# A change to a kernel

A Trainium2 kernel in raw Bass. Each change is traced through the code before it is run; then its result is given, and at the end why.

## The inputs

From the reference program:

~~~python
kernel_name = 'mk_decoder_postln_d2_seqx_r8_8e0897'
~~~

The reference program's inputs, by name, type and shape:

~~~text
x: float32 [4, 256, 256]
ctx_512: float32 [4, 512, 64]
L0_attn_Wq: float32 [256, 256]
L0_attn_Wk: float32 [256, 256]
L0_attn_Wv: float32 [256, 256]
L0_attn_Wo: float32 [256, 256]
L0_xattn_Wq: float32 [2048, 256]
L0_xattn_w_kc_q: float32 [16, 128, 192]
L0_xattn_w_kc_kv: float32 [16, 128, 64]
L0_xattn_W_qr: float32 [16, 192, 64]
L0_xattn_W_kr: float32 [16, 64, 64]
L0_xattn_Wo: float32 [256, 2048]
L0_ffn_gate_w: float32 [8, 256]
L0_ffn_w13: float32 [8, 512, 256]
L0_ffn_w2: float32 [8, 256, 256]
L0_ffn_sw1: float32 [256, 256]
L0_ffn_sw2: float32 [256, 256]
L0_ffn_sw3: float32 [256, 256]
L0_ffn_expert_bias: float32 [8]
L1_attn_w_qkv: float32 [768, 256]
L1_attn_q_norm_w: float32 [256]
L1_attn_k_norm_w: float32 [256]
L1_attn_w_o: float32 [256, 256]
L1_xattn_Wq: float32 [2048, 256]
L1_xattn_w_kc_q: float32 [16, 128, 192]
L1_xattn_w_kc_kv: float32 [16, 128, 64]
L1_xattn_W_qr: float32 [16, 192, 64]
L1_xattn_W_kr: float32 [16, 64, 64]
L1_xattn_Wo: float32 [256, 2048]
L1_ffn_gate_w: float32 [32, 256]
L1_ffn_Wg: float32 [32, 256, 96]
L1_ffn_Wu: float32 [32, 256, 96]
L1_ffn_Wd: float32 [32, 96, 256]
L1_ffn_cWg: float32 [16, 256, 128]
L1_ffn_cWu: float32 [16, 256, 128]
L1_ffn_cWd: float32 [16, 128, 256]
~~~

## The kernel

This version passes the check below. Parts that the changes do not touch are left out, as marked.

~~~python
from contextlib import ExitStack
import numpy as np
import concourse.bass as bass
from concourse import mybir
F32 = mybir.dt.float32
F32R = mybir.dt.float32r
BF16 = mybir.dt.bfloat16
I32 = mybir.dt.int32
U32 = mybir.dt.uint32
ALU = mybir.AluOpType
ACT = mybir.ActivationFunctionType
AX = mybir.AxisListType
# ... lines 13 to 26 left out
CAP = B * S
DUMMY = E1 * CAP // P
# ... lines 29 to 35 left out
def program(nc, a, out):
    ctx = ExitStack()
    with ctx:
        rounded_buffers = {}
        def rat(kb, n):
            if (kb, n) not in rounded_buffers:
                with nc.sbuf_tensor(f"below_rounded{len(rounded_buffers)}", [P, int(kb * 256)], F32), \
                        nc.sbuf_tensor(f"rounded_at_{int(kb * 1024)}_{n}", [P, n], F32R) as t:
                    rounded_buffers[kb, n] = t[:, :]
            return rounded_buffers[kb, n]
        with nc.sbuf_tensor("mem", [P, 53120], F32) as mem:
            pass
        ps = [ctx.enter_context(nc.psum_tensor(f"ps{i}", [P, 512], F32)) for i in range(8)]
        def sem(name):
            return ctx.enter_context(nc.semaphore(name))
        def at(kb, n, dt=F32, pattern=None, **k):
            words = n if dt != BF16 else n // 2
            v = mem[:, int(kb * 256):int(kb * 256) + words]
            v = v if dt == F32 else v.bitcast(dt)
            return v.rearrange(pattern, **k) if pattern else v
# ... lines 56 to 62 left out
        KH, KL = ([rat(kb + 2 * b, L) for b in range(B)] for kb in (32, 192))
        QS = [rat(40 + 2 * h, B * S // 2) for h in range(H)]
        PW = at(72, NPAIR * D, pattern="p (g n) -> p g n", g=NPAIR)
        PR = [at(kb, L) for kb in (80, 82, 84, 86, 200, 202)]
        SB = [[1, 2, 7], [0, 1, 2, 7]]
        CT = [at(kb, NPAIR * B * S, pattern="p (g s) -> p g s", g=NPAIR) for kb in (136, 136)]
# ... lines 69 to 136 left out
        vT = at(56, DC * B * S, pattern="p (c s) -> p c s", c=DC)
        oT0 = at(64, DC * B * S, pattern="p (c s) -> p c s", c=DC)
        A0 = [at(80 + 2 * i, DC * D, pattern="p (m f) -> p m f", m=DC) for i in range(2)]
        AT0 = [at(84 + 2 * i, DC * D, pattern="p (c e) -> p c e", c=DC) for i in range(2)]
        a0nm, a0sum, a0rec = (col(2 * B).rearrange("p (b m) -> p b m", m=2) for _ in range(3))
        SC0 = float(1.0 / np.sqrt(8))
        wq_0 = at(128, H * D, pattern="p (h d) -> p h d", h=H)
        kcqa_0 = at(144, H * K, pattern="p (h k) -> p h k", h=H)
        kcqb_0 = at(152, H * K, pattern="p (h k) -> p h k", h=H)
        wqr_0 = at(160, NPAIR * DQ, pattern="p (g q) -> p g q", g=NPAIR)
        wkr_0 = at(166, NPAIR * DK, pattern="p (g d) -> p g d", g=NPAIR)
        kckv_0 = at(168, H * DK, pattern="p (h d) -> p h d", h=H)
        wo_0 = at(40, H * D, pattern="p (h n) -> p h n", h=H)
        NW = at(180, DC * H * DK, pattern="p (c n) -> p c n", c=DC)
        T1a = at(88, H * DK, pattern="p (h d) -> p h d", h=H)
        T1b = at(92, H * DK, pattern="p (h d) -> p h d", h=H)
        T2 = at(96, H * DK, pattern="p (h d) -> p h d", h=H)
        T2T = at(80, NPAIR * K, pattern="p (g k) -> p g k", g=NPAIR)
        NWT = at(56, NPAIR * D, pattern="p (g n) -> p g n", g=NPAIR)
        kvraw = at(192, B * KC * DK, pattern="p (n d) -> p n d", d=DK)
# ... lines 157 to 167 stand in the diff
        mrow = at(40, 2 * E0 * B * S, BF16, "p (m s) -> p m s", m=2 * E0)
        q8 = at(72, 2 * NT * D, BF16, "p (s t d) -> p s t d", s=4, t=4)
        qT8 = at(94, 2 * DC * B * S, BF16, "p (s c t) -> p s c t", s=4, c=DC)
        shT = at(86, 2 * B * S, pattern="p (m s) -> p m s", m=2)
        QM = [at(160 + 16 * i, E0 * DC * 512, BF16, "p (e c s) -> p e c s", e=E0, c=DC) for i in range(2)]
        HM = [at(kb, E0 * DC * 512, BF16, "p (e c s) -> p e c s", e=E0, c=DC) for kb in (136, 160, 176, 104)]
        sw2T = at(192, 2 * D, pattern="p (c n) -> p c n", c=2)
        sw1T = at(200, DC * HID, pattern="p (c n) -> p c n", c=DC)
        sw3T = at(202, DC * HID, pattern="p (c n) -> p c n", c=DC)
        sg0 = [at(194, 512), at(196, 512)]
        sh0 = [at(194 + i, D) for i in range(4)]
        gate0, gate1 = col(DC * E0).rearrange("p (c e) -> p c e", c=DC), col(DC * E1).rearrange("p (c e) -> p c e", c=DC)
        iota, bias0 = col(E1), col(E0)
        blkP = [col(16) for _ in range(2)]
        limita = [col(3 * 16).rearrange("p (v b) -> p v b", v=3) for _ in range(2)]
        limitw = [ps[0][:, 48 * i:48 * i + 48].rearrange("p (v b) -> p v b", v=3) for i in range(2)]
        limit_of = col(3)
        score0, choice0 = (col(NT * E0).rearrange("p (t e) -> p t e", e=E0) for _ in range(2))
        max0 = col(NT * 8).rearrange("p (t e) -> p t e", e=8)
        idx0 = col(NT * 8).bitcast(U32).rearrange("p (t e) -> p t e", e=8)
# ... lines 188 to 194 left out
        wo1 = [at(kb, 2 * D, pattern="p (c n) -> p c n", c=2) for kb in (134, 202)]
# ... lines 196 to 198 left out
        SQ, SK = ([rat(kb + 8 * i, 4 * D) for i in range(2)] for kb in (144, 148))
        qS, kS = ([rat(kb + 8 * b, 8 * S).rearrange("p (c s) -> p c s", c=8) for b in range(B)] for kb in (40, 72))
        V1 = [rat(104 + 2 * t, 2 * D).rearrange("p (h v d) -> p h v d", h=NH1, v=2) for t in range(NT)]
        junk, rb = at(138, 512), at(136, 512)
        qh, ra, qk1 = ([at(kb + 2 * i, 512) for i in range(2)] for kb in (120, 124, 140))
        pr1 = [at(120 + 2 * i, 512) for i in range(5)]
        PTh, PTl = ([rat(kb, 512) for kb in kbs] for kbs in ((130, 132, 136), (138, 140, 142)))
# ... lines 206 to 220 left out
        slots = nc.dram_tensor("slots", ((DUMMY + 1) * P, ROW), F32).ap()
# ... lines 222 to 230 left out
        sg1, ab1 = (at(kb, 2 * 256, pattern="p (i n) -> p i n", i=2) for kb in (35, 37))
# ... lines 232 to 236 left out
        lg1, score1, rw1, rank1 = (at(kb, NT * E1, pattern="p (t e) -> p t e", e=E1) for kb in (47, 48, 49, 60))
        hot1, prod1 = (at(kb, NT * K1 * E1, pattern="p (t j e) -> p t j e", j=K1, e=E1) for kb in (50, 54))
# ... lines 239 to 247 left out
        R = [at(kb, NT * D, pattern="p (t d) -> p t d", t=NT) for kb in (48, 56)]
# ... lines 249 to 267 left out
        def _(sp):
# ... lines 269 to 275 left out
            load(sp, "kv", kvraw, a["kv"])
            load(sp, "kv", kvtab, a["kvtab"])
            load(sp, "a0o", wo0, a["a0_wo"])
            for dst, name in ((wqr_0, "x0_wqr"), (wkr_0, "x0_wkr"), (kcqa_0, "x0_kcqa"),
                              (kcqb_0[0:64], "x0_kcqb"), (wq_0, "x0_wq")):
                load(sp, "x0fold", dst, a[name])
            load(sp, "x0proj", kckv_0, a["x0_kckv"])
            load(sp, "route", gate0, a["f0_gate"])
            load(sp, "route", gate1, a["f1_gate"])
            load(sp, "route", iota, a["iota"])
            load(sp, "route", bias0, a["f0_bias"])
            load(sp, "route", cst, a["f1_cst"])
            for k in range(NW8):
                if k >= 3:
                    sp.wait_ge(q_c, k - 2)
                if k == 4:
                    sp.wait_ge(a0_s, B)
                    load(sp, "x0proj", wo_0, a["x0_wo"])
                if k == EARLY8:
                    sp.wait_ge(ld["route"], 80)
                    sp.dma_start(blocks_of(sums[0])[:, NT:NT + 1, :], empty_row[:, 0:D].unsqueeze(1)).then_inc(s_fill, 16)
# ... lines 297 to 303 stand in the diff
            load(sp, "sw", sw3T, a["f0_sw3"])
            load(sp, "sw", sw2T, a["f0_sw2"])
            load(sp, "a1n", nw1, a["a1_norm"])
            sp.wait_ge(f_wt_ev, NW8 // 2)
            sp.wait_ge(f_wt, NW8 // 2)
            sp.wait_ge(f_up, 4)
            load(sp, "a1tab", rope1, a["a1_rope"])
            load(sp, "a1tab", mask1, a["a1_mask"])
            load(sp, "a1w", wqkv, a["a1_wqkv"])
            for i in range(2):
                load(sp, "a1w", wo1[i], a["a1_wo"][:, 2 * i:2 * i + 2, :])
            sp.wait_ge(o_ready, 3 * NT)
            for dst, name in ((kckv_1, "x1_kckv"), (wo_1, "x1_wo")):
                load(sp, "x1proj", dst, a[name])
            sp.wait_ge(a1_qp, NT)
            for dst, name in ((wqr_1, "x1_wqr"), (wkr_1, "x1_wkr")):
                load(sp, "x1fold", dst, a[name])
            sp.wait_ge(o_ready, 4 * NT)
            for dst, name in ((wq_1, "x1_wq"), (kcq_1, "x1_kcq")):
                load(sp, "x1q", dst, a[name])
            load(sp, "x1tab", qtab, a["x1_tab"])
# ... lines 325 to 338 left out
            for i in range(TILES):
# ... lines 340 to 343 left out
                row = sp.value_load(where[0:1, 2, i:i + 1], min_val=0, max_val=DUMMY * P)
# ... lines 345 to 355 left out
        def _(pe):
# ... lines 357 to 359 left out
            def output_and_layernorm(n, product, router=None):
# ... lines 361 to 365 left out
                        pe.wait_ge(xT_ready, g - 1)
                    for c in range(DC):
                        mm = pe.transpose(ps[4 + t % 2][:, c * P:(c + 1) * P], X[:, t, c * P:(c + 1) * P], ident)
                    mm.then_inc(xTp_ready, 1)
                def logits(t):
                    dst, gate, done, per = router
                    pe.wait_ge(xT_ready, NT * n + t + 1)
                    if t == 0:
                        pe.wait_ge(ld["route"], 80)
                    for c in range(DC):
                        mm = pe.matmul(dst(t), XT[:, c, t * P:(t + 1) * P], gate[:, c, :],
                                       start=c == 0, stop=c == DC - 1)
                    if (t + 1) % per == 0:
                        mm.then_inc(done, 1)
                for t in range(NT):
                    g = NT * n + t
                    if g >= 2:
                        pe.wait_ge(y_added, g - 1)
                    product(t, ps[2 + t % 2][:, 0:D]).then_inc(o_ready, 1)
                    if t >= 2 and not last:
                        transposes(t - 2)
# ... lines 387 to 394 stand in the diff
                    for t in range(NT - 2, NT + 1):
                        if t < NT:
                            transposes(t)
                        if router:
                            logits(t - 1)
            def channel_attention():
                pe.wait_ge(ld["xT"], 16)
                pe.wait_ge(ld["a0qk"], 16)
                for t in range(NT):
                    if t >= 2:
                        pe.wait_ge(a0_qk_ev, t - 1)
                    for c in range(DC):
                        mm = pe.matmul(ps[t % 2][:, :], XT[:, c, t * P:(t + 1) * P], wqk[:, c, :],
                                       start=c == 0, stop=c == DC - 1)
                    mm.then_inc(a0_qk, 1)
                pe.wait_ge(ld["a0v"], 16)
                for k in range(4):
                    m, h = k // 2, k % 2
                    if k >= 2:
                        pe.wait_ge(a0_v_ev, k - 1)
# ... lines 415 to 532 left out
                    k = half * NPAIR + p
                    if p >= 3:
                        pe.wait_ge(x_qlo, k - 2)
                    elif half == 1:
                        pe.wait_ge(x_exp, UNITS // 2)
                    for c in range(DC):
                        mm = pe.matmul(ps[SB[0][k % 3]][:, :], NW[:, c, p * P:(p + 1) * P],
                                       XT[:, c, half * 512:(half + 1) * 512], start=c == 0, stop=c == DC - 1)
                    mm.then_inc(x_q, 1)
            def turned_probs_wait(lay, j, eng=pe):
                if lay == 0:
                    eng.wait_ge(x_tev_a, j + 1)
                elif j % 2:
                    eng.wait_ge(x_tev_d, j // 2 + 1)
                else:
                    eng.wait_ge(x_tev_a, UNITS + j // 2 + 1)
            def cross_attention(lay, first, end):
                u0, g0 = UNITS * lay, UNITS // 4 * lay
                for i in range(first, end + 8):
                    if i < end:
                        if i % (UNITS // 2) == 0:
# ... lines 554 to 560 stand in the diff
                        b, p = g // NPAIR, g % NPAIR
                        sb = SB[lay]
                        if i >= len(sb):
                            pe.wait_ge(x_exp, u0 + i + 1 - len(sb))
                        q = QS[2 * p + hh][:, (b % 2) * S + qt * P:(b % 2) * S + (qt + 1) * P]
                        pe.matmul(ps[sb[i % len(sb)]][:, :], q, KH[b], start=True, stop=False)
                        pe.matmul(ps[sb[i % len(sb)]][:, :], q, KL[b], start=False, stop=True).then_inc(x_s, 1)
                    j = i - 4
                    if first <= j < end:
                        pe.wait_ge(x_nrm, u0 + j + 1)
                        if j >= 2:
                            turned_probs_wait(lay, j - 2)
                        for k in range(KC):
                            mm = pe.transpose(ps[3 + j % 2][:, k * P:(k + 1) * P], PR[j % 6][:, k * P:(k + 1) * P], ident)
                        mm.then_inc(x_t, 1)
                    g = i // 4 - 2
                    if first <= 4 * g and i % 4 == 1:
                        b = g // NPAIR
                        turned_probs_wait(lay, 4 * g + 2)
                        turned_probs_wait(lay, 4 * g + 3)
                        if g >= 2:
                            pe.wait_ge(x_ctx, g0 + g - 1)
                        for k in range(KC):
                            for hh in range(2):
                                mm = pe.matmul(ps[5 + g % 2][64 * hh:64 * hh + 64, 0:S], KV[:, b * KC + k, 0, :],
                                               PT[g % 2][:, k, hh, :], start=k == 0, stop=k == KC - 1)
                        mm.then_inc(x_pv, 1)
            def cross_attention_out(lay):
                def product(t, bank):
                    pe.wait_ge(x_ctx, UNITS // 4 * lay + (NPAIR if t < 2 else UNITS // 4))
                    for p in range(NPAIR):
                        mm = pe.matmul(bank, CT[lay][:, p, t * P:(t + 1) * P], PW[:, p, :], start=p == 0, stop=p == NPAIR - 1)
                    return mm
                return product
            def weights_turned(f, bank, parts, copied):
                pe.wait_ge(q_d, 2 * f + 2)
                pe.wait_ge(f_wt_ev, copied)
                dst = bank[:, :].bitcast(BF16).rearrange("p (c n) -> p c n", c=DC)
                for kk in range(2):
                    for r in range(2):
                        for c in range(DC):
                            o = kk * 256 + r * P
# ... lines 603 to 609 stand in the diff
                for f in range(EARLY8 // 2, NW8 // 2):
                    weights_turned(f, ps[4 + f % 2], late8[2 * f - EARLY8:2 * f - EARLY8 + 2], f - 1)
                pe.wait_ge(f_hot, 1)
                for f in range(4 * E0):
                    j, e, h = f // (2 * E0), f // 2 % E0, f % 2
                    if f < 2:
                        pe.wait_ge(f_wt_ev, NW8 // 2)
                    if f >= 2:
                        pe.wait_ge(f_mr_ev, f - 1)
                    for t in range(4):
                        hot = hot0b[:, j, 4 * h + t, e:e + 1].to_broadcast([P, P])
                        mm = pe.matmul(ps[4 + f % 2][:, t * P:(t + 1) * P], hot, identb, start=True, stop=True)
                    mm.then_inc(f_mr, 1)
                def token_transposes(s):
                    pe.wait_ge(q_d, NW8 + 2 * s + 2)
                    if s >= 2:
                        pe.wait_ge(f_qt_ev, s - 1)
                    dst = ps[6 + s % 2][:, :].bitcast(BF16).rearrange("p (c t) -> p c t", c=DC)
                    for t in range(4):
                        for c in range(DC):
                            mm = pe.transpose(dst[:, c, t * P:(t + 1) * P], q8[:, s, t, c * P:(c + 1) * P], identb)
# ... lines 631 to 644 left out
                def hidden_transposes(s):
                    pe.wait_ge(q_d, NW8 + 8 + 2 * s + 2)
# ... lines 647 to 894 left out
                    pe.transpose(ps[4 + i % 2][:, P:2 * P], ab1[:, i % 2, I1:I1 + IC1], ident).then_inc(e_t, 1)
                def down(i):
                    pe.wait_ge(e_t_ev, i + 1)
                    if i >= 2:
                        pe.wait_ge(e_y, i - 1)
                    dst = ps[6 + i % 2][:, 0:D]
                    pe.matmul(dst, aT2[0:I1, i % 2, 0, :], mem[0:I1, bass.ds(at_large[i] + 4 * I1, D)], start=True, stop=False)
                    pe.matmul(dst, aT2[:, i % 2, 1, :], mem[:, bass.ds(at_small[i] + 4 * IC1, D)], start=False, stop=True)                      .then_inc(e_dn, 1)
                rows_turned(0)
                for n in range(TILES + 2):
                    if n + 1 < TILES:
                        rows_turned(n + 1)
                    if n < TILES:
                        gates(n)
                    if 1 <= n <= TILES:
                        acts_turned(n - 1)
                    if n >= 2:
                        down(n - 2)
            channel_attention()
            context_transposed(0)
# ... lines 915 to 921 stand in the diff
            experts_layer0()
            output_and_layernorm(2, experts_layer0_out)
            window_attention()
            output_and_layernorm(3, window_attention_out)
            fold_layer1()
            pe.wait_ge(fold_ev, FOLDS1)
            context_transposed(1)
            for half in range(2):
                queries_layer1(half)
                cross_attention(1, half * UNITS // 2, (half + 1) * UNITS // 2)
            output_and_layernorm(4, cross_attention_out(1), (lambda t: ps[RB[t // 2]][:, t % 2 * E1:(t % 2 + 1) * E1], gate1, e_log, 2))
            dispatch_layer1()
            experts_layer1()
        @block.vector
        def _(dve):
            def step(ins):
                link(dve, dve_step, "dve", ins)
            def output_and_layernorm(n):
                def normalise(t):
                    g = NT * n + t
                    dve.wait_ge(rstd_ready, g + 1)
                    dve.tensor_scalar(X[:, t, :], X[:, t, :], aggr[:, t, 0:1], rstd[:, t:t + 1],
                                      ALU.subtract, ALU.mult).then_inc(xn_ready, 1)
                for t in range(NT):
                    g = NT * n + t
                    if g == 0:
                        dve.wait_ge(ld["x"], 16)
                    dve.wait_ge(o_ready, g + 1)
                    dve.tensor_tensor(X[:, t, :], ps[2 + t % 2][:, 0:D], X[:, t, :], ALU.add).then_inc(y_added, 1)
                    dve.wait_ge(y_added, g + 1)
                    step(dve.bn_stats(stats, X[:, t, :]))
                    dve.bn_aggr(aggr[:, t, :], stats).then_inc(var_ready, 1)
                    dve.wait_ge(var_ready, g + 1)
# ... lines 955 to 963 stand in the diff
                    dve.wait_ge(a0_v, k + 1)
                    dve.tensor_copy(vT[:, k // 2, (k % 2) * 512:(k % 2 + 1) * 512], ps[2 + k % 2][:, :]).then_inc(a0_v_ev, 1)
                def neg_max(b):
                    dve.wait_ge(a0_s, b + 1)
                    sc = ps[4 + b % 2][:, :].rearrange("p (m f) -> p m f", m=DC)
                    step(dve.tensor_reduce(a0nm[:, b, :], sc, AX.X, ALU.max, negate=True))
                    dve.tensor_scalar(a0nm[:, b, :], a0nm[:, b, :], SC0, None, ALU.mult).then_inc(a0_max, 1)
# ... lines 971 to 977 stand in the diff
                    for m in range(DC):
                        last = dve.tensor_scalar(A0[b % 2][:, m, :], A0[b % 2][:, m, :], a0rec[:, b, m:m + 1], None, ALU.mult)
# ... lines 980 to 989 stand in the diff
                    if lay == 0:
                        dve.tensor_copy(KH[b], ps[6 + b % 2][:, :]).then_inc(kvt_hi, 1)
                        dve.wait_ge(kvt_hi, b + 1)
                    dve.tensor_tensor(KL[b], ps[6 + b % 2][:, :], KH[b].bitcast(F32), ALU.subtract).then_inc(kvt_ev, 1)
            def low_queries(k, bank):
                dve.wait_ge(x_qhi, k + 1)
                for hh in range(2):
                    r, o = slice(64 * hh, 64 * hh + 64), slice(64 - 64 * hh, 128 - 64 * hh)
                    q = QS[2 * (k % NPAIR) + hh]
                    last = dve.tensor_tensor(q[o, :], ps[bank][r, :], q[r, :].bitcast(F32), ALU.subtract)
                last.then_inc(x_qlo, 1)
            def cross_attention(lay, first, end):
                u0, g0 = UNITS * lay, UNITS // 4 * lay
                for i in range(first, end + 4):
                    if lay == 0 and i % (UNITS // 2) == 0 and i < end:
                        for k in range(8 * (2 * i // UNITS), 8 * (2 * i // UNITS) + 8):
                            low_queries(k, SB[0][k % 3])
                    if i < end:
                        dve.wait_ge(x_s, u0 + i + 1)
                        dve.tensor_reduce(nmax[:, i % 8:i % 8 + 1], ps[SB[lay][i % len(SB[lay])]][:, :], AX.X, ALU.max, negate=True)\
# ... lines 1010 to 1022 left out
                    if lay == 0:
                        k, part = EARLY8 + i // 5, i % 5
                        if k < NW8 and part < 3:
                            exponents(k, raww[k % 3], part)
                        if EARLY8 < k <= NW8 and part >= 3:
                            clipped(k - 1, rndw[(k - 1) % 4], late8[k - 1 - EARLY8], part - 3)
            def by_block(v):
                return v.rearrange("p (k b) -> p k b", b=BLK)
            def exponents(k, src, part=None):
                pw = blkP[k % 2]
                ex, limits = (expw[k % 2], limitw[k % 2]) if k < NW8 else (expa[k % 2], limita[k % 2])
                if part in (None, 0):
                    if k < NW8:
                        dve.wait_ge(raw_ld[k % 3], 16 * (k // 3 + 1))
                    if k >= 2:
                        dve.wait_ge(q_c, k - 1)
                    step(dve.tensor_scalar(ex.bitcast(I32), src.bitcast(I32), 0x7F800000, None, ALU.bitwise_and))
                if part in (None, 1):
                    step(dve.tensor_reduce(pw, by_block(ex), AX.X, ALU.max))
                    step(dve.tensor_tensor(limits, pw.unsqueeze(1).to_broadcast([P, 3, 16]),
                                           limit_of.unsqueeze(2).to_broadcast([P, 3, 16]), ALU.mult))
                if part in (None, 2):
                    dve.scalar_tensor_tensor(by_block(ex), by_block(ex), 1.5 * 2.0 ** 20, per_block(limits[:, 2, :]),
                                             ALU.mult, ALU.max).then_inc(q_a, 1)
            def per_block(v):
                return v.unsqueeze(2).to_broadcast([P, 16, BLK])
            def clipped(k, r, dst, part=None):
                limits = limitw[k % 2] if k < NW8 else limita[k % 2]
                if part in (None, 0):
                    dve.wait_ge(q_c, k + 1)
                    step(dve.tensor_tensor(by_block(r), by_block(r), per_block(limits[:, 0, :]), ALU.min))
                if part in (None, 1):
                    dve.tensor_tensor(by_block(dst), by_block(r), per_block(limits[:, 1, :]), ALU.max).then_inc(q_d, 1)
            def experts_layer0():
# ... lines 1057 to 1109 left out
                for n in range(9):
                    k = NW8 + n
                    if n < 8:
# ... lines 1113 to 1120 left out
                        exponents(k, rawa[k % 2])
                    if n >= 1:
                        clipped(k - 1, rnda[(k - 1) % 2], piece(n - 1))
# ... lines 1124 to 1133 left out
                for w in range(16):
                    k = NW8 + 8 + w // 2
# ... lines 1136 to 1140 left out
                    if w % 2 == 1:
                        dve.wait_ge(f_hh, w + 1)
                        exponents(k, rawa[k % 2])
                    if w % 2 == 1 and w >= 3:
                        clipped(k - 1, rnda[(k - 1) % 2], piece(w // 2 - 1))
                    if w == 15:
                        clipped(k, rnda[k % 2], piece(7))
# ... lines 1148 to 1301 left out
            def tables_layer1():
# ... lines 1303 to 1321 left out
                dve.tensor_scalar(where[:, 2, :], ps[3][:, 192:256], float(P), float(DUMMY * P), ALU.mult, ALU.add).then_inc(e_tabs, 1)
# ... lines 1323 to 1353 left out
                        acts(n)
                    if 1 <= n <= TILES:
                        acts_turned(n - 1)
                    if n >= 3:
                        weighted(n - 3)
                def normalise(t):
                    dve.wait_ge(rstd_ready, 5 * NT + t + 1)
                    dve.tensor_scalar(X[:, t, :], X[:, t, :], aggr[:, t, 0:1], rstd[:, t:t + 1],
                                      ALU.subtract, ALU.mult).then_inc(xn_ready, 1)
                for t in range(NT):
                    g = 5 * NT + t
                    dve.wait_ge(s_back[t // 4], 64)
                    dve.tensor_tensor(X[:, t, :], R[0][:, t, :], R[1][:, t, :], ALU.add).then_inc(y_added, 1)
                    dve.wait_ge(y_added, g + 1)
                    step(dve.bn_stats(stats, X[:, t, :]))
                    dve.bn_aggr(aggr[:, t, :], stats).then_inc(var_ready, 1)
                    dve.wait_ge(var_ready, g + 1)
                    if t >= 1:
                        normalise(t - 1)
                normalise(NT - 1)
            for v, limit in enumerate((448.0 * 2.0 ** -8, -448.0 * 2.0 ** -8, 1.5 * 2.0 ** 6)):
# ... lines 1375 to 1383 stand in the diff
            output_and_layernorm(1)
            experts_layer0()
            output_and_layernorm(2)
            window_attention()
            output_and_layernorm(3)
            fold_layer1()
            context_transposed(1)
            for half in range(2):
                rotated_queries(half)
                cross_attention(1, half * UNITS // 2, (half + 1) * UNITS // 2)
            output_and_layernorm(4)
            for b in range(B):
                route_layer1(b)
            tables_layer1()
            experts_layer1()
        @block.scalar
        def _(act):
            def fold_copied(k):
                act.wait_ge(fold_mm, k + 1)
                folded(k, lambda dst, src: act.activation(dst, src, ACT.Copy)).then_inc(fold_ev_0, 1)
            def output_and_layernorm(n):
                if n == SUBLAYERS - 1:
                    return
                for t in range(-2 if n == 0 else 0, NT):
# ... lines 1408 to 1415 stand in the diff
                    act.wait_ge(xTp_ready, g + 1)
                    act.activation(XT[:, :, t * P:(t + 1) * P],
                                   ps[4 + t % 2][:, 0:D].rearrange("p (c s) -> p c s", c=DC), ACT.Copy)\
                       .then_inc(xT_ready, 1)
            def channel_attention():
                for t in range(NT):
                    act.wait_ge(a0_qk, t + 1)
                    act.activation(qk[:, t, :], ps[t % 2][:, :], ACT.Copy).then_inc(a0_qk_ev, 1)
                def exps(b):
                    act.wait_ge(a0_max, b + 1)
                    if b >= 2:
                        act.wait_ge(a0_t, b - 1)
                    for m in range(DC):
                        last = act.activation(A0[b % 2][:, m, :], ps[4 + b % 2][:, m * D:(m + 1) * D], ACT.Exp,
                                              bias=a0nm[:, b, m:m + 1], scale=SC0, accum_out=a0sum[:, b, m:m + 1])
                    last.then_inc(a0_exp, 1)
                exps(0)
                exps(1)
                for b in range(B):
                    if b + 2 < B:
                        exps(b + 2)
                    act.wait_ge(a0_av, b + 1)
                    act.activation(oT0[:, :, b * S:(b + 1) * S],
                                   ps[2 + b % 2][:, :].rearrange("p (m s) -> p m s", m=DC), ACT.Copy).then_inc(a0_o_ev, 1)
            def high_queries(k, bank):
                for hh in range(2):
                    r = slice(64 * hh, 64 * hh + 64)
                    last = act.activation(QS[2 * (k % NPAIR) + hh][r, :], ps[bank][r, :], ACT.Copy)
                last.then_inc(x_qhi, 1)
            def cross_attention(lay, first, end):
                u0, g0 = UNITS * lay, UNITS // 4 * lay
                for i in range(first, end + 9):
                    if lay == 0 and i % (UNITS // 2) == 0 and i < end:
                        if i:
                            act.wait_ge(x_s, i)
                        for k in range(8 * (2 * i // UNITS), 8 * (2 * i // UNITS) + 8):
# ... lines 1452 to 1458 stand in the diff
                            act.wait_ge(x_t, u0 + i - 5)
                        act.activation(PR[i % 6], ps[SB[lay][i % len(SB[lay])]][:, :], ACT.Exp, bias=nmax[:, i % 8:i % 8 + 1],
                                       accum_out=esum[:, i % 8:i % 8 + 1]).then_inc(x_exp, 1)
                    j = i - 4
                    if first <= j < end and (lay == 0 or j % 2 == 0):
                        g = j // 4
                        act.wait_ge(x_t, u0 + j + 1)
                        if g >= 2:
                            act.wait_ge(x_pv, g0 + g - 1)
                        act.activation(PT[g % 2][:, :, j % 2, (j // 2 % 2) * P:(j // 2 % 2 + 1) * P],
                                       ps[3 + j % 2][:, :].rearrange("p (k s) -> p k s", k=KC), ACT.Copy)\
                           .then_inc(x_tev_a, 1)
                    g = i // 4 - 3
                    if i % 4 == 0 and first <= 4 * g:
                        b, p = g // NPAIR, g % NPAIR
                        act.wait_ge(x_pv, g0 + g + 1)
                        act.activation(CT[lay][:, p, b * S:(b + 1) * S], ps[5 + g % 2][:, 0:S], ACT.Copy).then_inc(x_ctx, 1)
            def weights_copied(f, bank):
                act.wait_ge(f_wt, f + 1)
                dst = w13T[:, :, f * 512:(f + 1) * 512] if f < 8 else w2T[:, :, (f - 8) * 512:(f - 7) * 512]
                act.activation(dst, bank[:, :].bitcast(BF16).rearrange("p (c n) -> p c n", c=DC), ACT.Copy).then_inc(f_wt_ev, 1)
            def experts_layer0():
                act.wait_ge(f_log, 1)
                act.activation(score0.rearrange("p t e -> p (t e)"), ps[0][:, 0:NT * E0], ACT.Sigmoid).then_inc(f_sig, 1)
                for f in range(EARLY8 // 2, NW8 // 2):
                    weights_copied(f, ps[4 + f % 2])
# ... lines 1485 to 1571 left out
            def experts_layer1():
                for b in range(B):
                    two = slice(2 * b, 2 * b + 2)
                    act.wait_ge(e_log, b + 1)
                    act.wait_ge(e_cent, b + 1)
                    act.activation(score1[:, two, :].rearrange("p t e -> p (t e)"), ps[RB[b]][:, 0:64], ACT.Sigmoid).then_inc(e_sig, 1)
                    act.activation(rw1[:, two, :].rearrange("p t e -> p (t e)"), lg1[:, two, :].rearrange("p t e -> p (t e)"), ACT.Exp)\
                       .then_inc(e_exp, 1)
                def rows_turned(i):
                    act.wait_ge(e_xt, i + 1)
                    if i >= 2:
                        act.wait_ge(e_gu, i - 1)
                    act.activation(xT1[:, i % 2, :, :], ps[i % 2][:, 0:D].rearrange("p (c s) -> p c s", c=DC), ACT.Copy).then_inc(e_xte, 1)
                rows_turned(0)
                for n in range(TILES):
                    if n + 1 < TILES:
                        rows_turned(n + 1)
                    act.wait_ge(e_gu, n + 1)
                    if n >= 2:
                        act.wait_ge(e_a, n - 1)
                    act.activation(sg1[:, n % 2, 0:I1 + IC1], ps[2 + n % 2][:, 0:I1 + IC1], ACT.Silu).then_inc(e_silu, 1)
# ... lines 1593 to 1600 stand in the diff
            experts_layer0()
            output_and_layernorm(2)
            window_attention()
            output_and_layernorm(3)
            for half in range(2):
                narrow_queries(half)
                cross_attention(1, half * UNITS // 2, (half + 1) * UNITS // 2)
            output_and_layernorm(4)
            experts_layer1()
        @block.gpsimd
        def _(pool):
            def step(ins):
                link(pool, pool_step, "pool", ins)
            def output_and_layernorm(n):
# ... lines 1615 to 1621 stand in the diff
                step(pool.tensor_scalar(vareps[:, t:t + 1], aggr[:, t, 1:2], 1.0, LN_EPS, ALU.mult, ALU.add))
                pool.tensor_tensor(rstd[:, t:t + 1], vareps[:, t:t + 1], mhalf, ALU.pow).then_inc(rstd_ready, 1)
            def rotate_context():
                pool.wait_ge(ld["kv"], 32)
                def by_batch(v, d0, d1):
                    return v.rearrange("p (b k) d -> p b k d", b=B)[:, :, :, d0:d1]
                def table(i, d0, d1):
                    return kvtab[:, i:i + 1, :, d0:d1].to_broadcast([P, B, KC, d1 - d0])
                hf = DK // 2
                pool.tensor_tensor(by_batch(KV[:, :, 0, :], 0, DK), by_batch(kvraw, 0, DK), table(0, 0, DK), ALU.mult)
                pool.tensor_tensor(by_batch(kvtmp, 0, hf), by_batch(kvraw, hf, DK), table(1, 0, hf), ALU.mult)
                step(pool.tensor_tensor(by_batch(kvtmp, hf, DK), by_batch(kvraw, 0, hf), table(1, hf, DK), ALU.mult))
                pool.tensor_tensor(KV[:, :, 1, :], KV[:, :, 0, :], kvtmp, ALU.add).then_inc(kv_rot, 1)
                pool.wait_ge(kv_rot, 1)
                pool.tensor_copy(KV[:, :, 0, :], KV[:, :, 1, :]).then_inc(kv_rot, 1)
            def cross_attention(lay):
                u0 = UNITS * lay
                for i in range(UNITS):
                    pool.wait_ge(x_rec, u0 + i + 1)
                    pool.tensor_scalar(PR[i % 6], PR[i % 6], rinv[:, i % 8:i % 8 + 1], 1.0, ALU.mult, ALU.mult)\
                        .then_inc(x_nrm, 1)
                    k, part = EARLY8 + i // 5, i % 5
                    if lay == 0 and k < NW8 and part >= 3:
                        rounded(k, raww[k % 3], expw[k % 2], rndw[k % 4], part - 3)
            def rounded(k, src, ex, r, part=None):
# ... lines 1647 to 1649 left out
                if part in (None, 1):
                    if 4 <= k < EARLY8 + 4:
                        pool.wait_ge(f_wt, min((k - 4) // 2 + 1, EARLY8 // 2))
# ... lines 1653 to 1656 left out
            def experts_layer0():
                for n in range(16):
                    k = NW8 + n
# ... lines 1660 to 1687 left out
                        .then_inc(a1_nm, 1)
            def experts_layer1():
                pool.wait_ge(s_fill, 16 * (NW8 - EARLY8 + 2))
                for t in range(NT):
                    pool.wait_ge(e_pos, t // 2 + 1)
                    for j in range(K1):
                        pool.indirect_dma_start(slots, bass.IndirectOffsetOnAxis(ap=pos[:, t, j:j + 1].bitcast(U32), axis=0),
                                                XW[:, t, :], None, bounds_check=DUMMY * P - 1, oob_is_err=True).then_inc(s_scat, 16)
                pool.wait_ge(s_keep, 16 * NT)
                for i in range(TILES):
                    pool.wait_ge(e_y, i + 1)
                    if i >= 2:
                        pool.wait_ge(s_add[i % 2], 16 * (i // 2))
                    pool.indirect_dma_start(sums[i % 2], bass.IndirectOffsetOnAxis(ap=rows1[:, i % 8, IDX:IDX + 1].bitcast(U32), axis=0),
                                            y1[:, i % 4, :], None, bounds_check=B * S + P - 1, oob_is_err=True,
                                            compute_op=ALU.add).then_inc(s_add[i % 2], 16)
            pool.memset(ones, 1.0)
            pool.memset(onesb, 1.0)
            pool.memset(mhalf2, -0.5)
            step(pool.memset(mhalf, -0.5))
# ... lines 1708 to 1714 stand in the diff
            output_and_layernorm(1)
            experts_layer0()
            output_and_layernorm(2)
            window_attention()
            output_and_layernorm(3)
            cross_attention(1)
            output_and_layernorm(4)
            experts_layer1()
            output_and_layernorm(5)
def layouts(i):
    f = np.float32
    def rows(w, n=P):
        w = np.asarray(w)
        return np.ascontiguousarray(w.reshape(w.shape[0] // n, n, w.shape[1]).transpose(1, 0, 2))
    def T(w):
        return np.asarray(w).T
    def rope(length, dim, pairs):
        inv = (f(1.0) / f(10000.0) ** (np.arange(0, dim, 2, dtype=f) / f(dim))).astype(f)
        fr = np.arange(length, dtype=f)[:, None] * inv[None, :]
        s, c = np.sin(fr), np.cos(fr)
# ... lines 1735 to 1815 left out
    cst[:E1, 435] = e * (CAP // P) - DUMMY
# ... lines 1817 to 1832 left out
~~~

## The check

Each version is built for the chip and then run in the instruction-level simulator with its race detector on. The run must end, and the outputs must be finite and agree with the reference within bounds. A version can fail by a data race, a semaphore race, a deadlock, NaN or inf, wrong values, a read of memory that it has not written, or a refusal by the build. The simulator fills memory that was never written with NaN and refuses most reads of bytes that still belong to an earlier tile. The race detector takes semaphore waits and drains, with what follows from them, as order. Queue order serves between TensorE's matmuls and transposes, except in the row-tile case below; on another engine it does not order a compute instruction's write after an earlier compute instruction's read, whatever the distance. It also counts as data races, when nothing orders them, two engines on one PSUM bank and 32-partition quadrant, reads included; two matmuls from different row tiles of one tiling mode into one bank and quadrant; and two Pool instructions in which different Q7 cores both read or both write the same 16 partitions, the cores being counted from each operand's start partition. A wait on an engine's compute instruction covers its earlier compute instructions. Most reads of SBUF or PSUM bytes last written under another tensor's name are refused, padding included.

## Change 1, to the kernel above

~~~diff
--- before.py
+++ after.py
@@ -157,11 +157,11 @@
         kvtmp = at(196, B * KC * DK, pattern="p (n d) -> p n d", d=DK)
         kvtab = at(188, 2 * KC * DK, pattern="p (a k d) -> p a k d", a=2, k=KC)
         FOLDS0, FOLDS1 = 20, 28
-        NW8, EARLY8 = 24, 12
+        NW8, EARLY8 = 24, 8
         raww = [at(176, 512), at(178, 512), col(512)]
         expw = [at(172, 512), at(174, 512)]
         rndw = [at(188 + i, 512, BF16) for i in range(4)]
-        late8 = [at(kb, 512, BF16) for kb in [128 + i for i in range(8)] + [168 + i for i in range(4)]]
+        late8 = [at(kb, 512, BF16) for kb in [120 + i for i in range(16)]]
         rawa, expa, rnda = [at(152, 512), at(154, 512)], [at(156, 512), at(158, 512)], [at(82, 512, BF16), at(83, 512, BF16)]
         w13T = at(104, DC * E0 * 2 * HID, BF16, "p (c n) -> p c n", c=DC)
         w2T = at(120, 2 * E0 * D, BF16, "p (c n) -> p c n", c=2)
@@ -297,7 +297,7 @@
                     sp.dma_start(blocks_of(sums[1]), empty_row[:, 0:D].unsqueeze(1).to_broadcast([P, NT + 1, D])).then_inc(s_fill, 16)
                 sp.dma_start(raww[k % 3], a["f0_w"][:, k, :]).then_inc(raw_ld[k % 3], 16)
                 if k >= EARLY8:
-                    b0, b1 = 22 * (k - EARLY8), min(22 * (k - EARLY8) + 22, DUMMY + 1)
+                    b0, b1 = 17 * (k - EARLY8), min(17 * (k - EARLY8) + 17, DUMMY + 1)
                     sp.dma_start(blocks_of(slots)[:, b0:b1, :], empty_row.unsqueeze(1).to_broadcast([P, b1 - b0, ROW])).then_inc(s_fill, 16)
             sp.wait_ge(o_ready, 2 * NT)
             load(sp, "sw", sw1T, a["f0_sw1"])
@@ -387,8 +387,8 @@
                     if n == 0:
                         fold_layer0(4 + 2 * t)
                         fold_layer0(5 + 2 * t)
-                    if n == 0 and t in (0, 2, 6):
-                        early_weights(2 + (t + 1) // 3)
+                    if n == 0 and t in (2, 6):
+                        early_weights(t // 4 + 1)
                     if t >= 3 and router:
                         logits(t - 3)
                 if not last:
@@ -554,7 +554,7 @@
                             if lay == 0:
                                 queries_layer0(2 * i // UNITS)
                                 if i == 0:
-                                    early_weights(5)
+                                    early_weights(3)
                             pe.wait_ge(x_qlo, 16 * lay + 8 * (2 * i // UNITS) + 8)
                             pe.wait_ge(kvt_ev, B * lay + B)
                         g, qt, hh = i // 4, i // 2 % 2, i % 2
@@ -603,7 +603,7 @@
                             mm = pe.transpose(dst[:, c, o:o + P], parts[kk][:, r * 256 + c * P:r * 256 + (c + 1) * P], identb)
                 mm.then_inc(f_wt, 1)
             def early_weights(f):
-                weights_turned(f, ps[1 if f < 5 else 3], [rndw[(2 * f + kk) % 4] for kk in range(2)], f)
+                weights_turned(f, ps[1 if f < 3 else 3], [rndw[(2 * f + kk) % 4] for kk in range(2)], f)
             def experts_layer0():
                 pe.wait_ge(xT_ready, 2 * NT)
                 pe.wait_ge(q_d, NW8)
@@ -915,7 +915,7 @@
             pe.wait_ge(s_identb, 1)
             for k in (0, 2):
                 fold_start(k)
-                early_weights(k // 2)
+            early_weights(0)
             output_and_layernorm(0, channel_attention_out)
             cross_attention(0, 0, UNITS)
             output_and_layernorm(1, cross_attention_out(0), (lambda t: ps[0][:, t * E0:(t + 1) * E0], gate0, f_log, NT))
@@ -955,9 +955,9 @@
                     if t >= 1:
                         normalise(t - 1)
                     if n == 0 and t % 2 == 0:
-                        exponents(8 + t // 2, raww[(8 + t // 2) % 3])
+                        exponents(4 + t // 2, raww[(4 + t // 2) % 3])
                     elif n == 0:
-                        clipped(7 + t // 2, rndw[(7 + t // 2) % 4], rndw[(7 + t // 2) % 4])
+                        clipped(3 + t // 2, rndw[(3 + t // 2) % 4], rndw[(3 + t // 2) % 4])
                 normalise(NT - 1)
             def channel_attention():
                 for k in range(4):
@@ -971,7 +971,6 @@
                 neg_max(0)
                 neg_max(1)
                 dve.wait_ge(a0_qk_ev, NT)
-                exponents(0, raww[0])
                 for b in range(B):
                     dve.wait_ge(a0_exp, b + 1)
                     step(dve.reciprocal(a0rec[:, b, :], a0sum[:, b, :]))
@@ -980,10 +979,8 @@
                     last.then_inc(a0_nrm, 1)
                     if b + 2 < B:
                         neg_max(b + 2)
-                    exponents(b + 1, raww[(b + 1) % 3])
                     dve.wait_ge(a0_t, b + 1)
                     dve.tensor_copy(AT0[b % 2].rearrange("p c e -> p (c e)"), ps[6 + b % 2][:, :]).then_inc(a0_t_ev, 1)
-                    clipped(b, rndw[b % 4], rndw[b % 4])
             def context_transposed(lay):
                 for b in range(B):
                     dve.wait_ge(kvt_mm, B * lay + b + 1)
@@ -1375,9 +1372,10 @@
                 step(dve.memset(limit_of[:, v:v + 1], limit))
             channel_attention()
             context_transposed(0)
-            for k in range(5, 8):
+            for k in range(4):
                 exponents(k, raww[k % 3])
-                clipped(k - 1, rndw[(k - 1) % 4], rndw[(k - 1) % 4])
+                if k >= 1:
+                    clipped(k - 1, rndw[(k - 1) % 4], rndw[(k - 1) % 4])
             output_and_layernorm(0)
             clipped(EARLY8 - 1, rndw[(EARLY8 - 1) % 4], rndw[(EARLY8 - 1) % 4])
             cross_attention(0, 0, UNITS)
@@ -1408,8 +1406,8 @@
                     if n == 0 and t + 2 < NT:
                         fold_copied(4 + 2 * (t + 2))
                         fold_copied(5 + 2 * (t + 2))
-                    if n == 0 and t + 2 in (0, 2, 6):
-                        weights_copied(2 + (t + 3) // 3, ps[1])
+                    if n == 0 and t + 2 in (2, 6):
+                        weights_copied((t + 2) // 4 + 1, ps[1])
                     if t < 0:
                         continue
                     g = NT * n + t
@@ -1452,7 +1450,7 @@
                             act.wait_ge(x_q, k + 1)
                             high_queries(k, SB[0][k % 3])
                         if i == 0:
-                            weights_copied(5, ps[3])
+                            weights_copied(3, ps[3])
                     if i < end:
                         act.wait_ge(x_max, u0 + i + 1)
                         if i >= 6:
@@ -1593,8 +1591,7 @@
             channel_attention()
             for k in range(4):
                 fold_copied(k)
-                if k % 2:
-                    weights_copied(k // 2, ps[1])
+            weights_copied(0, ps[1])
             output_and_layernorm(0)
             cross_attention(0, 0, UNITS)
             output_and_layernorm(1)
@@ -1615,7 +1612,7 @@
                 for t in range(NT):
                     rstd_of(NT * n + t, t)
                     if n == 0 and t % 2 == 0:
-                        k = 8 + t // 2
+                        k = 4 + t // 2
                         rounded(k, raww[k % 3], expw[k % 2], rndw[k % 4])
             def rstd_of(g, t):
                 pool.wait_ge(var_ready, g + 1)
@@ -1708,7 +1705,7 @@
             pool.wait_ge(ld["ident"], 16)
             pool.tensor_copy(identb, ident).then_inc(s_identb, 1)
             rotate_context()
-            for k in range(8):
+            for k in range(4):
                 rounded(k, raww[k % 3], expw[k % 2], rndw[k % 4])
             output_and_layernorm(0)
             cross_attention(0)
~~~

### Trace

1. Hunks in order.
 - `EARLY8` goes 12 to 8, and `late8` becomes 16 one-KiB blocks at 120..135 KiB.
 - SP fills `slots` 17 blocks per trip.
 - PE does early turns 1 and 2 at `t in (2, 6)`, turn 3 at cross attention `i == 0`, and turn 0 after both `fold_start` calls. Banks are ps[1], then ps[3] for f=3.
 - DVE takes pieces 4..7 in layernorm 0, drops pieces 0..4 from channel attention, and does 0..3 after `context_transposed(0)`.
 - ACT copies follow the PE numbering.
 - Pool rounds 0..3, then 4..7.

2. Sizes. `QS` has H blocks of 2 KiB from 40 up to `PW` at 72, so H=16 and NPAIR=8. `KH` has four blocks, so B=4, and B*S=1024. UNITS is 4·B·NPAIR=128. `lg1` gives E1=32, so DUMMY=256.

3. Do 16 late pieces fit in the cross-attention loop? `k = EARLY8 + i//5`. Piece 23 has exponents at i=75..77 and Pool rounding at i=78,79. `clipped(23)` runs at k=24, i=83,84. All are below 128. The index `k - 1 - EARLY8` runs 0..15, which matches the 16 entries.

4. The late pieces now cross i=64, where DVE runs `low_queries(8..15)`. Can that lock up? DVE waits there on x_qhi, hence on ACT with `x_s` 64 and PE with `x_exp` 64. Units 0..63 need x_max from DVE trips below 64. Pool's rounding for those trips needs q_a from DVE parts 0..2 of the same group, which are earlier. No cycle is printed.

5. Fill: trips k=8..23 are 16. 17·15=255 and the last range is 255..257, which is DUMMY+1. Pool waits for `16 * (NW8 - EARLY8 + 2)`, that is 18 DMAs: 16 plus two for `sums`. The fill at k==8 still follows `ld["route"]` 80. The count closes.

6. Piece numbering on DVE. The pre-loop gives exponents 0..3 and clipped 0..2. Layernorm 0: t=0 exponents(4), t=1 clipped(3), t=4 exponents(6), t=7 clipped(6). Then `clipped(EARLY8 - 1)` is 7. Cross attention starts with exponents(8), and its first clip is piece 8 at i=8. No piece is skipped or doubled, so q_a and q_d counts reach 24. Pool's order 0..3, 4..7, 8..23 agrees.

7. SP's k=4 trip loads `wo_0` after `q_c` 2, which now comes after DVE's channel attention and context. Could PE's fold wait on that load while DVE waits on PE? DVE's prior waits are on a0 and kvt work, which PE issues before the folds. Exponents(0), (1) and clipped(0) wait only on raw_ld and q_c. Pool runs `rotate_context` first and needs only loads. q_c reaches 2 without the folds, so the load arrives.

8. Early turns. f=0 waits q_d 2, met in the pre-loop.
 - PE t=2: f=1 waits q_d 4, that is clipped(3) at DVE t=1. That needs o_ready 2, already issued, and q_c 4 from Pool's pre-loop.
 - PE t=6: f=2 waits q_d 6, clipped(5) at DVE t=5. That needs rounded(5) at Pool t=2, whose f_wt wait is min((5-4)//2+1, 4)=1.
 - Rounded(6) needs f_wt 2, given at PE t=2.
 - f=3 at i==0 waits q_d 8, which DVE gives by clipped(7) before its cross attention. Pool's rounded(7) needs only f_wt 2.
 
9. ACT. At t=0 it does fold 8, 9, then `weights_copied(1)`; PE at t=2 issues transposes(0), fold 8, 9, early(1). At t=4, fold 16, 17 and copy 2 match PE t=6. PE's transposes(4) there need xT_ready 3, from ACT t=2. Copy 0 follows folds 0..3 on both engines. The fold bodies are left out; the printed order agrees.

10. PSUM. `limitw` lies in ps[0]. Its first writer, exponents(0), still follows `dve.wait_ge(a0_qk_ev, NT)`. Layer 0's cross attention uses banks 1, 2, 7, 3, 4, 5, 6, so later clips in ps[0] meet nothing there. Router logits in ps[0] follow xT_ready of layernorm 1, hence later DVE instructions. For f=1, 2 in ps[1], `f_wt_ev` of f is awaited. f=3 in ps[3] is copied by ACT before its exp of unit 0, and PE's j=0 transpose into ps[3] follows x_nrm, hence that exp. The Trainium skill counts a collision per bank and quadrant, and these waits separate the engines.

11. Ring `rndw`: piece k reuses the block of k-4. For k=8..11 the guard `k < EARLY8 + 4` asks f_wt 3, 3, 4, 4, which covers turns 2 and 3. From k=12 the old reader is DVE's clip k-4, which precedes exponents(k) and its q_a on DVE. Rounded's wait lines are left out; the passing code leans on the same chain for pieces 16..23.

12. `late8` at 120..127 overlaps `w2T`. Does ACT overwrite unread pieces? `w2T` is two 4 KiB halves, so f=8 writes KiB 120 and 124, blocks 0 and 4, read by turns 4 and 6. `act.wait_ge(f_wt, f + 1)` asks 9, so PE has finished turns 4..8. The last, f=11, writes 123 and 127, blocks 3 and 7, read by turns 5 and 7. Turns 8..11 read 128..135, which no w2T copy touches.

13. In `experts_layer0`, turn 4 waits f_wt_ev 3 with bank ps[4] free of earlier turns. Turn 6 waits 5, which is the copy of turn 4. Slices run `late8[0:2]` to `late8[14:16]`. The late copies of f=4..7 land in `w13T` at 108..111 and 116..119, already its own region.

14. Who else holds 120..127 in cross attention 0? Printed buffers there are `w2T` and layer-1 attention's `qh`, `ra`, `pr1`, all later. Lines 69 to 136 are left out, and whatever channel attention keeps there is finished before DVE passes o_ready 8. `wq_0` at 128..135 was already reused by the old `late8`. Any other occupant is unseen, as is any early writer of 128..135 in the experts, now read until turn 11.

15. Removed DVE work in channel attention: its waits were raw_ld, q_c and step links on its own buffers. The remaining reciprocal and max steps keep their own links, and `AT0` copies keep a0_t.

16. Forecast: counts, indices and waits agree throughout. The riskiest new access is ACT's `w2T` copy over `late8` blocks, closed by `act.wait_ge(f_wt, f + 1)`. What is left is an unseen occupant of 120..135 KiB, so a pass is expected.

Verdict before the run: it passes the check (chance of passing: 77 in 100).

### Result

The version passed the check. It also gave the right result on a Trainium2 chip.

## Why change 1 passed

A near version deadlocked:

~~~text
DeadlockException: Deadlock detected!
simulate(): machine quiescent with 27 timeline(s) still parked — deadlock:
  core 0 I-12257: parked on SemWait { wait: SyncWait { sync_type: semaphore, id: 110, ant_name: Some("out_ready"), wait_mode: sem_ge_imm, wait_value: Some(8), wait_reg: None }, receive_overhead_ns: 7 }
  core 0 I-1556: parked on SemWait { wait: SyncWait { sync_type: semaphore, id: 159, ant_name: Some("q_clipped"), wait_mode: sem_ge_imm, wait_value: Some(8), wait_reg: None }, receive_overhead_ns: 12 }
[cut]
~~~

From that version to this one:

~~~diff
--- before.py
+++ after.py
@@ -389,5 +389,5 @@
                         fold_layer0(5 + 2 * t)
                     if n == 0 and t in (2, 6):
-                        early_weights(t // 3 + 1)
+                        early_weights(t // 4 + 1)
                     if t >= 3 and router:
                         logits(t - 3)
@@ -1408,5 +1408,5 @@
                         fold_copied(5 + 2 * (t + 2))
                     if n == 0 and t + 2 in (2, 6):
-                        weights_copied((t + 2) // 3 + 1, ps[1])
+                        weights_copied((t + 2) // 4 + 1, ps[1])
                     if t < 0:
                         continue
~~~

The easiest place to break is the third early turn, placed inside PE's layernorm 0 loop. `weights_turned` begins with `pe.wait_ge(q_d, 2 * f + 2)`, and in that loop DVE clips only pieces 3 to 6. Piece 7 is clipped after `output_and_layernorm(0)` returns.

With `early_weights(t // 4 + 1)`, t=6 gives f=2 and a wait for `q_d` 6. `clipped(5)` meets it at DVE t=5, which needs `o_ready` 6; PE has already issued the products that bring it to 7. Turn 3 waits until cross attention's `i == 0`.

The near version's `t // 3 + 1` gives f=3 at t=6, hence a wait for `q_d` 8. That needs `clipped(7)`, behind DVE's `dve.wait_ge(o_ready, g + 1)` with g=7. PE gives the eighth `o_ready` only at t=7, behind its own wait.

The message shows exactly these values: `out_ready` 8 and `q_clipped` 8. It names no engines, so DVE and PE as the parked pair are likely. The ACT line changes in step, so that its copies match the turns.

The rule comes from the code: a wait in an in-order stream must not need an increment that depends on that stream's later work.

The trace in hindsight. Step 8 decided it: it set `q_d` 6 at PE t=6 against `clipped(5)` at DVE t=5, and placed f=3 after `clipped(7)`. Step 6 supplied the piece order that this needs.

Step 16 called the `w2T` copy the riskiest access. Step 12 closes that one correctly, but the near version failed at the place that step 8 had closed.

Steps 9, 11 and 14 rested partly on left-out lines: fold bodies, the wait lines of `rounded`, and occupants of 120 to 135 KiB. The simulator pass settles these for the checker: no race, deadlock or stale read was found. The right result on the chip is a separate observation of that run and does not by itself prove an ordering.

To carry over. When pipelined work is renumbered across engine loops, compute each moved wait's value per trip and check that the producer reaches it using only what the waiting engine has already issued.
